# A change to a kernel

A Trainium2 kernel in Tile for eight cores. Each change is traced through the code before it is run; then its result is given, and at the end why.

## The inputs

From the reference program:

~~~python
kernel_name = 'mk_seq_preln_d1_jaxref_r8_4e3b61'
~~~

The reference program's inputs, by name, type and shape, before any split over the cores:

~~~text
L0_attn_in_seq: bfloat16 [16, 256, 128]
L0_attn_t_k: bfloat16 [128, 128]
L0_attn_t_v: bfloat16 [128, 128]
L0_attn_t_q: bfloat16 [128, 128]
L0_attn_W1: bfloat16 [32, 128]
L0_attn_b1: bfloat16 [32]
L0_attn_W2: bfloat16 [128, 32]
L0_attn_b2: bfloat16 [128]
L0_ffn_attn_norm_w: bfloat16 [128]
L0_ffn_ffn_norm_w: bfloat16 [128]
L0_ffn_qkv_w: bfloat16 [128, 1536]
L0_ffn_qkv_b: bfloat16 [1536]
L0_ffn_proj_w: bfloat16 [1024, 128]
L0_ffn_proj_b: bfloat16 [128]
L0_ffn_attn_sink: bfloat16 [16]
L0_ffn_gate_w: bfloat16 [128, 32]
L0_ffn_gate_b: bfloat16 [32]
L0_ffn_W_up: bfloat16 [32, 128, 256]
L0_ffn_W_down: bfloat16 [32, 128, 128]
~~~

## The kernel

This version passes the check below. Parts that the changes do not touch are left out, as marked.

~~~python
import math
from contextlib import ExitStack
import ml_dtypes
import numpy as np
import concourse.bass as bass
import concourse.tile as tile
from concourse import mybir
DT = mybir.dt
F32, F32R, BF, F16 = DT.float32, DT.float32r, DT.bfloat16, DT.float16
AF = mybir.ActivationFunctionType
ALU = mybir.AluOpType
AX = mybir.AxisListType
ET = mybir.EngineType
NT = 16
EPS = 1e-5
CLR = 0.001 * 2.0 / (256 * 128)
NEG = -1.0e30
def input_shard_spec():
    return {}
def _consts():
    dh = 64
    inv = 1.0 / 150000.0 ** (np.arange(0, dh, 2, dtype=np.float32) / dh)
# ... lines 23 to 26 left out
    sg = np.tile(np.array([-1.0, 1.0]), 32)[:, None]
    cc = np.concatenate([cos, -sg * cos], 0)
    ss = np.concatenate([sg * sin, sin], 0)
# ... lines 30 to 36 left out
class Sched:
    LAT = {"PE": 200, "ACT": 200, "DVE": 160, "POOL": 200, "SP": 0}
    SELF = {"PE": 0, "ACT": 160, "DVE": 125, "POOL": 60, "SP": 0}
    def __init__(self, slots):
        self.slots = {c: {i: 0 for i in range(n)} for c, n in slots.items()}
        self.ops, self.held, self.uses = [], {}, {}
    def op(self, key, alts, deps=(), acq=(), rel=(), lat=0):
        if isinstance(alts, tuple):
            alts = [alts]
        o = dict(key=key, alts=alts, deps=[d for d in deps if d], acq=acq, rel=rel, lat=lat, end=None, i=len(self.ops))
        for r in rel:
            self.uses[r] = self.uses.get(r, 0) + 1
        self.ops.append(o)
        return o
    def slot(self, name):
        return self.held[name][1]
    def run(self):
        free = {e: 0 for e in self.LAT}
        todo = list(self.ops)
        last = {}
        while todo:
            cand = []
            for o in todo:
                if any(d["end"] is None for d in o["deps"]):
                    continue
                t0, ok = 0, True
                for c, _ in o["acq"]:
                    f = self.slots[c]
                    if not f:
                        ok = False
                        break
                    t0 = max(t0, min(f.values()))
                if not ok:
                    continue
                for e, dur, fn in o["alts"]:
                    t = max(free[e], t0)
                    for d in o["deps"]:
                        t = max(t, d["end"] + (self.SELF[e] if d["eng"] == e else self.LAT[d["eng"]]) + d["lat"])
                    cand.append((t, o["key"], o["i"], e, dur, fn, o))
            assert cand, "scheduling is stuck"
            t, _, _, e, _, _, _ = min(cand, key=lambda c: c[:3])
            t, _, _, e, dur, fn, o = min((c for c in cand if c[3] == e and c[0] <= t + 40), key=lambda c: c[1:3])
            for c, name in o["acq"]:
                f = self.slots[c]
                k = min(f, key=lambda k: (f[k], k))
                del f[k]
                self.held[name] = (c, k)
            fn()
            o["eng"], o["end"] = e, t + dur
            free[e] = t + dur
            for name in o["rel"]:
                self.uses[name] -= 1
                last[name] = max(last.get(name, 0), t + dur + 150)
                if not self.uses[name]:
                    c, k = self.held[name]
                    self.slots[c][k] = last[name]
            todo.remove(o)
        return free
def kernel(tc, ins, outs):
    nc = tc.nc
    A = {k.replace("L0_attn_", "").replace("L0_ffn_", ""): v for k, v in ins.items()}
    out = outs[0]
    mm = nc.tensor.matmul
    act = nc.scalar.activation
    V = nc.vector
    G = nc.gpsimd
    es = ExitStack()
    with es:
        cst = es.enter_context(tc.sbuf_pool(name="cst", bufs=1))
        wk = es.enter_context(tc.sbuf_pool(name="wk", bufs=2))
        def ct(shape, dt, name):
            return cst.tile(shape, dt, name=name)
# ... lines 109 to 127 left out
        wup = ct([128, 32, 256], BF, "wup")
# ... lines 129 to 135 left out
        x_all = scp.tile([128, 32, 128], BF, name="x_all")
        row = lambda n: A[n].rearrange("(o f) -> o f", o=1)
        def ldx(c0, c1):
            nc.sync.dma_start(out=x_all[:, 2 * c0:2 * c1].rearrange("p (t i) d -> p t i d", i=2), in_=xin[:, c0:c1])
# ... lines 140 to 180 left out
        man.enter_context(tc.manual_schedule(engines={ET.PE, ET.Activation, ET.DVE, ET.Pool}))
        kw = dict(skip_group_check=True)
# ... lines 183 to 194 left out
        idb = ct([128, 128], BF, "idb")
        idh = ct([128, 128], F16, "idh")
        onesr = ct([1, 128], F32R, "onesr")
        def rstd(dst, var, n, c1=1.0, c0=EPS):
            t = wk.tile([128, n], F32, name="rstd_t")
            V.tensor_scalar(t[:], var, c1, c0, op0=ALU.mult, op1=ALU.add)
            G.tensor_tensor(dst, t[:], mhalf[:, 0:n], op=ALU.pow)
        xlT = scp.tile([128, NT, 256], BF, name="xlT")
        zk = scp.tile([128, NT, 4, 128], BF, name="zk")
        wall = scp.tile([128, NT, 160], F32, name="wall")
# ... lines 205 to 209 left out
        KY = ct([128, 256], BF, "KY")
        Ab = [ct([128, 32], BF, f"Ab_{i}") for i in range(2)]
        w2b = [ct([128, 128], BF, f"w2b_{i}") for i in range(2)]
        CC = [ct([128, 353], BF, f"CC_{i}") for i in range(2)]
# ... lines 214 to 219 left out
        with ps1:
            pA = ps1.enter_context(tc.psum_pool(name="pA", bufs=1))
            AB = pA.tile([128, 64], F32, name="AP_")
            AP_ = AB[:, 0:32]
            BP_ = AB[:, 32:64]
            U = pA.tile([128, 161], F32, name="U")
            warm = pA.tile([128, 512], F32, name="warm")
            pav = warm[:, 448:512].rearrange("p (i f) -> p i f", i=2)
            def keep_warm(n=1, w=448, dst=None):
                for _ in range(n):
                    mm((warm if dst is None else dst)[:, 0:w], wz[:, 0:128], wz[:, 0:w], start=True, stop=True)
            ST = {}
            def prep_bn(t, i):
                if i == 0:
                    ST[t] = wk.tile([128, 2, 6], F32, name="st", bufs=3)
                V.bn_stats(ST[t][:, i], x_all[:, 2 * t + i])
            def prep_stats_a(t):
                st = wk.tile([128, 2, 6], F32, name="st", bufs=3)
                for i in range(2):
                    V.bn_stats(st[:, i], x_all[:, 2 * t + i])
                ST[t] = st
            def prep_aggr(t):
                st = ST[t]
                mv = wk.tile([128, 2, 2], F32, name="mv", bufs=3)
                for i in range(2):
                    V.bn_aggr(mv[:, i], st[:, i])
                ST[t] = mv
            def prep_stats_b(t):
                prep_aggr(t)
                prep_var(t)
            def prep_var(t):
                mv = ST[t]
                ve = wk.tile([128, 2], F32, name="ve", bufs=3)
                V.tensor_scalar(ve[:], mv[:, :, 1], 1.0, EPS, op0=ALU.mult, op1=ALU.add)
                ST[t] = (mv, ve)
            def prep_stats(t):
                prep_stats_a(t)
                prep_stats_b(t)
            RS = {}
            def prep_pow(t):
                RS[t] = wk.tile([128, 2], F32, name="rs", bufs=3)
                G.tensor_tensor(RS[t][:], ST[t][1][:], mhalf[:, 0:2], op=ALU.pow)
            def prep_norm(t):
                mv, _ = ST[t]
                x = xl[t % 3]
                if t < 2:
                    for i in range(2):
                        V.tensor_scalar(x[:, i, 1:128], x_all[:, 2 * t + i, 1:128], mv[:, i, 0:1], RS[t][:, i:i + 1], op0=ALU.subtract, op1=ALU.mult)
                    return
                xc = wk.tile([128, 2, 128], BF, name="xc", bufs=3)
                G.tensor_tensor(xc[:], x_all[:, 2 * t:2 * t + 2], mv[:, :, 0:1].broadcast_to([128, 2, 128]), op=ALU.subtract)
                prep_pow(t)
                G.tensor_tensor(x[:, :, 1:128], xc[:, :, 1:128], RS[t][:].unsqueeze(2).broadcast_to([128, 2, 127]), op=ALU.mult)
            def prep_tr_pe(t):
                p = pA.tile([128, 256], BF, name="pZ")
                for i in range(2):
                    nc.tensor.transpose(p[:, 128 * i:128 * i + 128], xl[t % 3][:, i], idb[:])
                return p
            def prep_tr(t):
                p = prep_tr_pe(t)
                V.tensor_copy(xlT[:, t], p[:])
            def prep_pz(t):
                pz = pA.tile([128, 512], F32, name="pZ")
                for i in range(2):
                    mm(pz[:, 256 * i:256 * i + 256], xlT[:, t, 128 * i:128 * i + 128], KY[:], start=True, stop=True)
                return pz
            def prep_zk(t, pz):
                act(zk[:, t, :, 1:128], pz[:].rearrange("p (a b) -> p a b", a=4)[:, :, 1:128], AF.Copy)
            def make_gm(k):
                p = pA.tile([128, 64], F32, name="pGM")
                mm(p[:, 0:32], dWp[:], w2b[k][:, 0:32], start=True, stop=True)
                mm(p[:, 32:64], w2b[k][:], w2b[k][:, 0:32], start=True, stop=True)
                V.tensor_copy(CC[k][:, 289:353], p[:])
            tkf = ct([128, 128], F32, "tkf")
            ck = wk.tile([128, 2], F32, name="ck")
            kq = wk.tile([128, 256], BF, name="kq")
            dW = wk.tile([128, 128], F32, name="dW")
            w1T = wk.tile([128, 32], F32, name="w1T")
# ... lines 298 to 307 left out
            p1 = pA.tile([128, 32], BF, name="pbd")
# ... lines 309 to 320 left out
            pz = pA.tile([128, 512], F32, name="side")
# ... lines 322 to 329 left out
            p1 = pA.tile([128, 128], BF, name="pGM")
# ... lines 331 to 346 left out
            st4 = wk.tile([128, 4, 6], F32, name="st4")
            mv4 = wk.tile([128, 4, 2], F32, name="mv4")
            nm4 = wk.tile([128, 4], F32, name="nm4")
# ... lines 350 to 359 left out
            pst = wk.tile([128, 2, 6], F32, name="pst0")
            SD = {}
            def side_pe(t):
                def bankof():
                    SD["p"] = pA.tile([128, 512], F32, name="side")
                    return SD["p"]
# ... lines 366 to 428 left out
            rs4 = wk.tile([128, 4], F32, name="rs4")
# ... lines 430 to 437 left out
            for t in range(NT):
# ... lines 439 to 441 left out
                pat = pA.tile([128, 512], F32, name="pa")
                mm(pat[0:32, 0:256], Ab[k][:], xlT[:, t], start=True, stop=True)
                act(hT[k][0:32, :], pat[0:32, 0:256], AF.Gelu)
                pbx = pA.tile([128, 512], F32, name="pbd")
# ... lines 446 to 450 left out
                dg = wk.tile([128, 2, 32], F32, name="dg")
# ... lines 452 to 490 left out
                rr = wk.tile([128, 2, 161], BF, name="rr")
# ... lines 492 to 506 left out
                da = wk.tile([128, 2, 32], BF, name="da")
# ... lines 508 to 529 left out
        q2 = atp.tile([128, 2, 16, 256], F32R, name="q2")
        K2 = atp.tile([128, 2, 4, 256], F32R, name="K2")
        x2 = ct([128, 4, 128], F32, "x2")
        h2T = ct([128, 2, 256], F16, "h2T")
        xs = ct([128, 4, 128], F32, "xs")
        cT = [ct([32, 256], BF, f"cT_{b}") for b in range(2)]
        cds = [nc.dram_tensor(f"c_bcast{b}", [32, 256], BF) for b in range(2)]
        ob = ct([128, 4, 128], BF, "ob")
        every = [atp.tile([128, 8, 256], BF, name=f"every{b}") for b in range(2)]
        ov = out.rearrange("(b r) (i p) d -> p r b i d", r=8, p=128)
        NM = [ct([128, 16], F32 if i % 2 else BF, f"nm_{i}") for i in range(4)]
        ESK = [ct([128, 16], F32, f"esk_{i}") for i in range(4)]
        YSB = [ct([128, 1024], F16, f"ysb_{i}") for i in range(4)]
        ps2 = ExitStack()
        with ps2:
            pB = ps2.enter_context(tc.psum_pool(name="pB", bufs=1))
            pO = ps2.enter_context(tc.psum_pool(name="pO", bufs=1))
            ptp = ps2.enter_context(tc.sbuf_pool(name="ptp", bufs=1))
            SC = Sched(dict(bank=7, side=3, pp0=2, pp1=2, pt0=2, pt1=2, t12=2, qf=2, yT=2, s=6, sc=6, a=6, u=4, cb=8))
            T, W = {}, {}
            def bk(name, shape=(128, 512), dt=F32):
                T[name] = pB.tile(list(shape), dt, name=f"bk{SC.slot(name)}")
                return T[name]
            def sb(name, pool, shape, dt, tag):
                T[name] = pool.tile(list(shape), dt, name=f"{tag}_{SC.slot(name)}")
                return T[name]
            def small(name, shape, tag, dt=F32):
                W[name] = wk.tile(list(shape), dt, name=tag, bufs=4)
                return W[name]
            def op(key, eng, dur, deps=(), acq=(), rel=(), lat=0):
                def deco(fn):
                    return SC.op(key, (eng, dur, fn), deps, acq, rel, lat)
                return deco
            hb = lambda b: h1T[:, 256 * b:256 * b + 256]
            def o_q(key, b, h, on_act, dep):
                nb, nq = ("pq", b, h), ("qf", b, h)
                @op(key, "PE", 140, [dep], [("bank", nb), ("side", ("side", b, h))])
                def m():
                    mm(bk(nb, (128, 256))[:], wq2[:, h], hb(b), start=True, stop=True)
                if not on_act:
                    @op(key, "DVE", 396, [m], rel=[nb, ("side", b, h)])
                    def r():
                        V.scalar_tensor_tensor(q2[:, b, h], T[nb][:], cols[:, h:h + 1], tab[:, 0:256], op0=ALU.add, op1=ALU.mult)
                    return r
                @op(key, "ACT", 358, [m], acq=[("qf", nq)], rel=[nb, ("side", b, h)])
                def f():
                    act(sb(nq, ptp, (128, 256), F32, "qf")[:], T[nb][:], AF.Identity, bias=cols[:, h:h + 1])
                @op(key, "POOL", 681, [f], rel=[nq])
                def r():
                    G.tensor_tensor(q2[:, b, h], T[nq][:], tab[:, 0:256], op=ALU.mult)
                return r
            def o_k(key, b, g, dep):
                nb, n1, ns = ("pk", b, g), ("t12", b, g), ("sidek", b, g)
                @op(key, "PE", 270, [dep], [("bank", nb), ("side", ns)])
                def m():
                    pk = bk(nb)
                    mm(pk[:, 0:256], wk3[:, g, 0:2].rearrange("p a b -> p (a b)"), hb(b), start=True, stop=True)
                    mm(pk[:, 256:512], wk3[:, g, 1:3].rearrange("p a b -> p (a b)"), hb(b), start=True, stop=True)
                @op(key, "DVE", 396, [m], [("t12", n1)], rel=[nb, ns])
                def t1():
                    V.scalar_tensor_tensor(sb(n1, ptp, (128, 512), F32, "t12")[:, 0:256], T[nb][:, 0:256], cols[:, 16 + g:17 + g], tab[:, 256:512], op0=ALU.add, op1=ALU.mult)
                @op(key, "DVE", 396, [m, t1], rel=[nb, ns])
                def t2():
                    V.scalar_tensor_tensor(T[n1][:, 256:512], T[nb][:, 256:512], cols[:, 20 + g:21 + g], tab[:, 512:768], op0=ALU.add, op1=ALU.mult)
                @op(key, "POOL", 679, [t1, t2], rel=[n1])
                def r():
                    G.tensor_tensor(K2[:, b, g], T[n1][:, 0:256], T[n1][:, 256:512], op=ALU.add)
                return r
            def o_v(key, tl, dep):
                nb = ("pv", tl)
                @op(key, "PE", 280, [dep], [("bank", nb), ("side", ("sv", tl))])
                def m():
                    pv = bk(nb, (128, 256))
                    mm(pv[:], h1T[:, 128 * tl:128 * tl + 128], wv[:], start=True, stop=False)
                    mm(pv[:], onesr[:, 0:128], bvr[:], start=False, stop=True)
                @op(key, "ACT", 358, [m], rel=[nb, ("sv", tl)])
                def r():
                    act(va[:, tl, :, 0:64], T[nb][:].rearrange("p (g f) -> p g f", g=4), AF.Copy)
                return r
            def o_unit(n, tl, g, qkv, vdep):
                b, i = divmod(tl, 2)
                nk, nh, h0 = 128 * (i + 1), 4 // (i + 1), 4 * g
                npp, npt = ("pp", tl, g), ("pt", tl, g)
                nm = NM[tl]
                ks, ke, kt = 100 * (n - 1), 100 * (n - 1) + 10, 100 * n
                red, banks = [], []
                for j in range(i + 1):
                    nb = ("S", tl, g, j)
                    banks.append(nb)
                    hq = h0 + j * nh
                    @op(ks, "PE", 530, qkv, [("bank", nb)] + ([(f"pp{i}", npp)] if j == 0 else []))
                    def S(nb=nb, hq=hq):
                        p = bk(nb)
                        mm(p[:], idb[:], maskb[:, 512 * i:512 * i + 512], start=True, stop=False, **kw)
                        for h in range(nh):
                            mm(p[:, nk * h:nk * h + nk], q2[:, b, hq + h, 128 * i:128 * i + 128], K2[:, b, g, 0:nk], start=False, stop=(h == nh - 1), **kw)
                    @op(ks, "DVE", 598, [S])
                    def R(nb=nb, hq=hq):
                        V.tensor_reduce(nm[:, hq:hq + nh], T[nb][:].rearrange("p (h k) -> p h k", h=nh), axis=AX.X, op=ALU.max, negate=True)
                    red.append(R)
                @op(ks, "DVE", 73, red)
                def N():
                    V.tensor_tensor(nm[:, h0:h0 + 4], nm[:, h0:h0 + 4], nsink[:, h0:h0 + 4], op=ALU.min)
                @op(ke, "POOL", 148, [N])
                def K():
                    G.tensor_tensor(ESK[tl][:, h0:h0 + 4], sinkb[:, h0:h0 + 4], nm[:, h0:h0 + 4], op=ALU.add)
                exps = []
                if i == 0:
                    @op(ke, "PE", 270, [N])
                    def M():
                        p = T[banks[0]]
                        mm(p[:].rearrange("p (h k) -> p h k", h=4), idb[:], nm[:, h0:h0 + 4].unsqueeze(2).broadcast_to([128, 4, 128]), start=False, stop=True, **kw)
                    @op(ke, "ACT", 478, [M, tabd], rel=[banks[0]])
                    def E():
                        pp = sb(npp, ptp, (128, 4, 128), F16, "pp0")
                        act(pp[:].rearrange("p h k -> p (h k)"), T[banks[0]][:], AF.Exp)
                    exps.append(E)
                else:
                    for j in range(2):
                        @op(ke, "ACT", 716, [N, tabd] + exps, rel=[banks[j]])
                        def E(j=j):
                            if j == 0:
                                sb(npp, ptp, (128, 4, 256), F16, "pp1")
                            for h in range(2):
                                act(T[npp][:, 2 * j + h], T[banks[j]][:, 256 * h:256 * h + 256], AF.Exp, bias=nm[:, h0 + 2 * j + h:h0 + 2 * j + h + 1])
                        exps.append(E)
                @op(kt + 30, "ACT", 97, [K, tabd])
                def X():
                    act(ESK[tl][:, h0:h0 + 4], ESK[tl][:, h0:h0 + 4], AF.Exp)
                nb = ("ptb", tl, g)
                @op(kt, "PE", 270 * (i + 1), exps, [("bank", nb), (f"pt{i}", npt)], rel=[npp])
                def Tr():
                    pt = bk(nb, (128, 512 * (i + 1)), F16)
                    for h in range(4):
                        for j in range(i + 1):
                            c = (h * (i + 1) + j) * 128
                            nc.tensor.transpose(pt[:, c:c + 128], T[npp][:, h, 128 * j:128 * j + 128], idh[:])
                @op(kt, "ACT", 478 + 426 * i, [Tr], rel=[nb])
                def C():
                    act(sb(npt, ptp, (128, 512 * (i + 1)), F16, f"ptS{i}")[:], T[nb][:], AF.Copy)
                ny = ("py", tl, g)
                @op(kt + 20, "PE", 140 * (i + 1), [C] + vdep, [("bank", ny)], rel=[npt])
                def Pv():
                    py = bk(ny, (128, 4, 65))
                    for h in range(4):
                        for j in range(i + 1):
                            c = (h * (i + 1) + j) * 128
                            mm(py[:, h], T[npt][:, c:c + 128], va[:, 2 * b + j, g], start=(j == 0), stop=(j == i))
                @op(kt + 20, "DVE", 73, [Pv, X])
                def D1():
                    V.tensor_tensor(small(ny, (128, 4), "dn")[:], T[ny][:, :, 64], ESK[tl][:, h0:h0 + 4], op=ALU.add)
                @op(kt + 20, "DVE", 94, [D1])
                def D2():
                    V.reciprocal(W[ny][:], W[ny][:])
                @op(kt + 20, "DVE", 335, [D2], rel=[ny])
                def D3():
                    V.tensor_tensor(YSB[tl][:, 256 * g:256 * g + 256].rearrange("p (h f) -> p h f", h=4), T[ny][:, :, 0:64], W[ny][:].unsqueeze(2).broadcast_to([128, 4, 64]), op=ALU.mult)
                return D3, exps + [X]
            def o_tail(key, tl, ys, ud):
# ... lines 689 to 692 left out
                def a():
                    py = bk(nb, (128, 1024), F16)
                    for c in range(8):
                        nc.tensor.transpose(py[:, 128 * c:128 * c + 128], YSB[tl][:, 128 * c:128 * c + 128], idh[:])
                    sb(ny, ptp, (128, 1024), F16, "yT")
                ev = []
                for j in range(2):
                    def c_act(j=j):
                        act(T[ny][:, 512 * j:512 * j + 512], T[nb][:, 512 * j:512 * j + 512], AF.Copy)
                    def c_dve(j=j):
                        V.tensor_copy(T[ny][:, 512 * j:512 * j + 512], T[nb][:, 512 * j:512 * j + 512])
                    ev.append(SC.op(key, [("ACT", 478, c_act), ("DVE", 598, c_dve)] if j else [("ACT", 478, c_act)], [a], rel=[nb]))
                @op(key, "PE", 640, ev, [("bank", nm)], rel=[ny])
                def m():
                    po = bk(nm, (128, 128))
                    mm(po[:], onesb[:, 0:128], rows[:, 0:128], start=True, stop=False)
                    for c in range(8):
                        mm(po[:], T[ny][:, 128 * c:128 * c + 128], projw[:, c], start=False, stop=(c == 7))
                @op(key, "DVE", 202, [m, ud], rel=[nm])
                def x():
                    V.tensor_tensor(x2[:, tl], T[nm][:], u[:, tl], op=ALU.add)
                @op(key, "ACT", 300, [x])
                def sq():
                    act(hn[:, tl], x2[:, tl], AF.Square, accum_out=small(("ss", tl), (128, 1), "ss")[:])
                @op(key, "DVE", 70, [sq])
                def ms():
                    V.tensor_scalar(small(("ms", tl), (128, 1), "ms")[:], W["ss", tl][:], 1.0 / 128, EPS, op0=ALU.mult, op1=ALU.add)
                @op(key, "POOL", 560, [ms])
                def pw():
                    G.tensor_tensor(small(("rs", tl), (128, 1), "rs3")[:], W["ms", tl][:], mhalf[:, 0:1], op=ALU.pow)
                @op(key, "DVE", 196, [pw])
                def h():
                    V.tensor_scalar(hn[:, tl], x2[:, tl], W["rs", tl][:], None, op0=ALU.mult)
                @op(key, "PE", 280, [h], [("bank", nh)])
                def t():
                    nc.tensor.transpose(bk(nh, (128, 128))[:], hn[:, tl], idf[:])
                @op(key, "ACT", 230, [t], rel=[nh])
                def h2():
                    act(h2T[:, b, tok], T[nh][:], AF.Copy, scale=cols[:, 25:26])
                @op(key, "PE", 100, [h2], [("bank", ng)])
                def gm():
                    pg = bk(ng, (128, 32))
                    mm(pg[:], h2T[:, b, tok], gatew[:], start=True, stop=False)
                    mm(pg[:], onesb[:, 0:128], rows[:, 128:160], start=False, stop=True)
                @op(key, "DVE", 98, [gm])
                def tp():
                    V.max(small(("top", tl), (128, 8), "top")[:], T[ng][:])
                @op(key, "DVE", 100, [tp])
                def lo():
                    V.tensor_scalar(small(("lo", tl), (128, 32), "lo")[:], T[ng][:], W["top", tl][:, 3:4], NEG, op0=ALU.is_lt, op1=ALU.mult)
                @op(key, "DVE", 100, [lo], rel=[ng])
                def su():
                    V.scalar_tensor_tensor(small(("sub", tl), (128, 32), "sub")[:], T[ng][:], W["top", tl][:, 0:1], W["lo", tl][:], op0=ALU.subtract, op1=ALU.add)
# ... lines 746 to 748 left out
                    def ex():
                        act(W["sub", tl][:], W["sub", tl][:], AF.Exp, accum_out=small(sm, (128, 1), "sm")[:])
                else:
                    @op(key, "ACT", 110, [su])
                    def th():
                        act(W["sub", tl][:], W["sub", tl][:], AF.Tanh, scale=0.5)
                    @op(key, "DVE", 80, [th])
                    def de():
                        V.tensor_scalar(W["lo", tl][:], W["sub", tl][:], -1.0, 1.0, op0=ALU.mult, op1=ALU.add)
                    @op(key, "DVE", 250, [de])
                    def dr():
                        V.reciprocal(W["lo", tl][:], W["lo", tl][:])
                    @op(key, "DVE", 160, [dr])
                    def ex():
                        V.scalar_tensor_tensor(W["sub", tl][:], W["sub", tl][:], 1.0, W["lo", tl][:], op0=ALU.add, op1=ALU.mult, accum_out=small(sm, (128, 1), "sm")[:])
                @op(key, "DVE", 70, [ex])
                def rc():
                    V.reciprocal(W[sm][:], W[sm][:])
                @op(key, "DVE", 80, [rc])
                def cw():
                    V.tensor_scalar(W["sub", tl][:], W["sub", tl][:], W[sm][:], None, op0=ALU.mult)
                @op(key, "PE", 150, [cw], [("bank", nct)])
                def ct_():
                    nc.tensor.transpose(bk(nct, (32, 128))[:], W["sub", tl][:], idf[:])
                @op(key, "DVE", 200, [ct_], rel=[nct])
                def cc():
                    V.tensor_copy(cT[b][:, tok], T[nct][:])
                return dict(x=x, h2=h2, cc=cc, ex=ex)
            def o_weights(key, b, tails):
                ops = {"h2": [t["h2"] for t in tails]}
                ccs = [t["cc"] for t in tails]
                @op(key, "SP", 400, ccs, lat=1900)
                def dm():
                    nc.sync.dma_start(out=cds[b][:, :], in_=cT[b][:])
                for e0 in range(8):
                    ncb = ("cb", b, e0)
                    if b and e0 < 2:
                        ev = []
                        for j in range(2):
                            np_ = ("pcb", e0, j)
                            @op(key + e0, "PE", 280, ccs, [("bank", np_)] + ([("cb", ncb)] if j == 0 else []))
                            def pb(e0=e0, j=j, np_=np_):
                                p = bk(np_)
                                for q in range(2):
                                    e = 4 * e0 + 2 * j + q
                                    mm(p[:, 256 * q:256 * q + 256], idb[0:32, e:e + 1].broadcast_to([32, 128]), cT[b][:], start=True, stop=True)
                            @op(key + e0, "ACT", 478, [pb] + ev, rel=[np_])
                            def cp(j=j, np_=np_, ncb=ncb):
                                if j == 0:
                                    sb(ncb, ptp, (128, 4, 256), BF, "cb")
                                act(T[ncb][:, 2 * j:2 * j + 2].rearrange("p a b -> p (a b)"), T[np_][:], AF.Copy)
                            ev.append(cp)
                        ops["cb", e0] = cp
                        continue
                    @op(key + e0, "SP", 800, [dm], [("cb", ncb)], lat=2300)
                    def cb(e0=e0, ncb=ncb):
                        nc.sync.dma_start(out=sb(ncb, ptp, (128, 4, 256), BF, "cb")[:], in_=cds[b][4 * e0:4 * e0 + 4, :].flatten().partition_broadcast(128))
                    ops["cb", e0] = cb
                @op(key + 200, "POOL", 679, [t["x"] for t in tails])
                def xo():
                    G.tensor_tensor(xs[:, 2 * b:2 * b + 2], x1[:, 2 * b:2 * b + 2], x2[:, 2 * b:2 * b + 2], op=ALU.add)
                ops["xs"] = xo
                return ops
            ACC = {}
            def o_expert(key, b, e, gt, barrier, prev):
                nb, ns, nsc, na, ncb = ("up", b, e), ("s", b, e), ("sc", b, e), ("a", b, e), ("cb", b, e // 4)
                @op(key, "PE", 266, gt["h2"] + [gt["cb", e // 4]], [("bank", nb)])
                def up():
                    pu = bk(nb, (128, 2, 256))
                    mm(pu[:, 1], wup[:, e, 128:256], h2T[:, b], start=True, stop=True)
                    mm(pu[:, 0], wup[:, e, 0:128], h2T[:, b], start=True, stop=True)
                @op(key, "ACT", 264, [up] + barrier, [("s", ns)])
                def si():
                    act(sb(ns, ptp, (128, 256), BF, "s")[:], T[nb][:, 1], AF.Silu)
                def cmul(eng):
                    eng.tensor_tensor(sb(nsc, ptp, (128, 256), BF, "sc")[:], T[ns][:], T[ncb][:, e % 4], op=ALU.mult)
                c = SC.op(key, [("POOL", 625, lambda: cmul(G)), ("DVE", 202, lambda: cmul(V))], [si, gt["cb", e // 4]], [("sc", nsc)], rel=[ns, ncb])
                if e % 2:
                    nu = ("u", b, e)
                    @op(key, "ACT", 264, [si], [("u", nu)], rel=[nb])
                    def eu():
                        act(sb(nu, ptp, (128, 256), BF, "ub")[:], T[nb][:, 0], AF.Copy)
                    @op(key, "DVE", 202, [c, eu], [("a", na)], rel=[nu, nsc])
                    def m():
                        V.tensor_tensor(sb(na, ptp, (128, 256), BF, "a")[:], T[nu][:], T[nsc][:], op=ALU.mult)
                else:
                    @op(key, "DVE", 335, [c, up], [("a", na)], rel=[nb, nsc])
                    def m():
                        V.tensor_tensor(sb(na, ptp, (128, 256), BF, "a")[:], T[nb][:, 0], T[nsc][:], op=ALU.mult)
                @op(key, "PE", 140, [m] + prev, rel=[na])
                def dn():
                    if e == 0:
                        ACC[b] = pO.tile([128, 2, 128], F32, name="pO")
                        mm(ACC[b][:].rearrange("p a b -> p (a b)"), zerob[:, 0:128], zerob[:, 0:256], start=True, stop=False, **kw)
                    for i in range(2):
                        mm(ACC[b][:, i], T[na][:, 128 * i:128 * i + 128], wdn[:, e], start=False, stop=(e == 31 and i == 1), **kw)
                return dn
            def o_out(key, b, dn, gt):
                @op(key, "DVE", 335, [dn, gt["xs"]])
                def o():
                    V.tensor_tensor(ob[:, 2 * b:2 * b + 2], ACC[b][:], xs[:, 2 * b:2 * b + 2], op=ALU.add)
                return o
            def gather(b):
                with tc.collective(replica_groups=[list(range(8))], shared_outs=[every[b][:]], sems=1) as cc:
                    (recv,) = cc.sems
                    cc.remote_dma_broadcast_einops(every[b][:], ob[:, 2 * b:2 * b + 2].rearrange("p a b -> p (a b)"), remote_sem=recv, repeat="R p f -> S p R f")
                    cc.wait_inc(recv, 16, acquire=[every[b][:]])
                for i in range(2):
                    nc.sync.dma_start(out=ov[:, :, b, i], in_=every[b][:, :, 128 * i:128 * i + 128])
            def o_x1(key, b):
                ng, np_ = ("pg", "x1"), ("po", "x1")
                xc = slice(256 * b, 256 * b + 256)
                @op(key, "PE", 140, [], [("bank", ng)])
                def pg():
                    mm(bk(ng, (32, 256))[:], bo[:, b], xloT[:, xc], start=True, stop=True)
                @op(key, "ACT", 264, [pg], rel=[ng])
                def gl():
                    act(hqT[0:32, xc], T[ng][:], AF.Gelu)
                @op(key, "ACT", 1380, [gl])
                def tb():
                    act(tiny[:], wz[0:1, 0:1], AF.Exp)
                @op(key, "PE", 400, [gl], [("bank", np_)])
                def po():
                    p = bk(np_, (128, 2, 128))
                    for i in range(2):
                        c = 256 * b + 128 * i
                        mm(p[:, i], xloT[:, c:c + 128], tqT[:], start=True, stop=False)
                        mm(p[:, i], hqT[:, c:c + 128], w2o[:, b], start=False, stop=True)
                @op(key, "DVE", 335, [po], rel=[np_])
                def x():
                    V.tensor_tensor(x1[:, 2 * b:2 * b + 2], T[np_][:], x0o[:, 2 * b:2 * b + 2], op=ALU.add)
                return x, tb
            def o_h1(key, b, dep):
                @op(key, "DVE", 404, [dep])
                def st():
                    s_ = small(("pst", b), (128, 2, 6), "pst")
                    for i in range(2):
                        V.bn_stats(s_[:, i], x1[:, 2 * b + i])
                @op(key, "DVE", 150, [st])
                def ag():
                    v = P2mv[b]
                    for i in range(2):
                        V.bn_aggr(v[:, i], W["pst", b][:, i])
                @op(key, "DVE", 150, [ag])
                def ev():
                    v = P2mv[b]
                    V.tensor_scalar(P2tv[b][:, 0:2], v[:, :, 1], 1.0 + EPS, EPS * EPS, op0=ALU.mult, op1=ALU.add)
                    V.tensor_scalar(P2tv[b][:, 2:4], v[:, :, 1], 1.0, EPS, op0=ALU.mult, op1=ALU.add)
                @op(key, "POOL", 664, [ev])
                def pw():
                    G.tensor_tensor(P2rs[b][:, 0:2], P2tv[b][:, 0:2], mhalf[:, 0:2], op=ALU.pow)
                hs = []
                for i in range(2):
                    @op(key, "DVE", 196, [pw])
                    def h(i=i):
                        V.tensor_scalar(hn[:, 2 * b + i], x1[:, 2 * b + i], P2mv[b][:, i, 0:1], P2rs[b][:, i:i + 1], op0=ALU.subtract, op1=ALU.mult)
                    hs.append(h)
                nb = ("h1", b)
                @op(key, "PE", 540, hs, [("bank", nb)])
                def t():
                    p = bk(nb, (128, 256))
                    for i in range(2):
                        nc.tensor.transpose(p[:, 128 * i:128 * i + 128], hn[:, 2 * b + i], idf[:])
                @op(key, "ACT", 358, [t], rel=[nb])
                def r():
                    act(hb(b), T[nb][:], AF.Copy, scale=cols[:, 24:25])
                return r, pw
            def o_u(key, b, dep):
                uc = xlc[:, 2 * b:2 * b + 2]
                @op(key, "POOL", 664, [dep])
                def pw():
                    G.tensor_tensor(P2rs[b][:, 2:4], P2tv[b][:, 2:4], mhalf[:, 0:2], op=ALU.pow)
                @op(key, "POOL", 679, [dep, pw])
                def a():
                    G.tensor_tensor(uc, x1[:, 2 * b:2 * b + 2], P2mv[b][:, :, 0:1].broadcast_to([128, 2, 128]), op=ALU.subtract)
                @op(key, "POOL", 679, [a])
                def r():
                    G.tensor_tensor(u[:, 2 * b:2 * b + 2], uc, P2rs[b][:, 2:4].unsqueeze(2).broadcast_to([128, 2, 128]), op=ALU.mult)
                return r
# ... lines 928 to 964 left out
~~~

## The check

Each version is built for the chip and then run in the instruction-level simulator with its race detector on. The run must end, and the outputs must be finite and agree with the reference within bounds. A version can fail by a data race, a semaphore race, a deadlock, NaN or inf, wrong values, a read of memory that it has not written, or a refusal by the build. The simulator fills memory that was never written with NaN and refuses most reads of bytes that still belong to an earlier tile. Tile gives a tile its slot at its first write; tiles of one tag take their slots in the order in which the code first writes them, while other ready work may be reordered; a deadlock over slots is found when the kernel is built.

## Change 1, to the kernel above

~~~diff
--- before.py
+++ after.py
@@ -49,7 +49,15 @@
         self.ops.append(o)
         return o
     def slot(self, name):
-        return self.held[name][1]
+        return self.held[name][1][0]
+    def ready(self, c):
+        if c == "full":
+            r = [r for r in (self.ready("bank"), self.ready("half2")) if r]
+            return min(r) if r else None
+        c, n = ("half", 2) if c == "half2" else (c, 1)
+        f = self.slots[c]
+        ks = sorted(f, key=lambda k: (f[k], k))[0:n]
+        return (f[ks[-1]], c, ks) if len(ks) == n else None
     def run(self):
         free = {e: 0 for e in self.LAT}
         todo = list(self.ops)
@@ -61,11 +69,11 @@
                     continue
                 t0, ok = 0, True
                 for c, _ in o["acq"]:
-                    f = self.slots[c]
-                    if not f:
+                    f = self.ready(c)
+                    if f is None:
                         ok = False
                         break
-                    t0 = max(t0, min(f.values()))
+                    t0 = max(t0, f[0])
                 if not ok:
                     continue
                 for e, dur, fn in o["alts"]:
@@ -77,10 +85,10 @@
             t, _, _, e, _, _, _ = min(cand, key=lambda c: c[:3])
             t, _, _, e, dur, fn, o = min((c for c in cand if c[3] == e and c[0] <= t + 40), key=lambda c: c[1:3])
             for c, name in o["acq"]:
-                f = self.slots[c]
-                k = min(f, key=lambda k: (f[k], k))
-                del f[k]
-                self.held[name] = (c, k)
+                _, c, ks = self.ready(c)
+                for k in ks:
+                    del self.slots[c][k]
+                self.held[name] = (c, ks)
             fn()
             o["eng"], o["end"] = e, t + dur
             free[e] = t + dur
@@ -88,8 +96,9 @@
                 self.uses[name] -= 1
                 last[name] = max(last.get(name, 0), t + dur + 150)
                 if not self.uses[name]:
-                    c, k = self.held[name]
-                    self.slots[c][k] = last[name]
+                    c, ks = self.held[name]
+                    for k in ks:
+                        self.slots[c][k] = last[name]
             todo.remove(o)
         return free
 def kernel(tc, ins, outs):
@@ -537,18 +546,20 @@
         ob = ct([128, 4, 128], BF, "ob")
         every = [atp.tile([128, 8, 256], BF, name=f"every{b}") for b in range(2)]
         ov = out.rearrange("(b r) (i p) d -> p r b i d", r=8, p=128)
-        NM = [ct([128, 16], F32 if i % 2 else BF, f"nm_{i}") for i in range(4)]
+        NM = [ct([128, 16], BF, f"nm_{i}") for i in range(4)]
+        NMF = {i: ct([128, 16], F32, f"nmf_{i}") for i in (1, 3)}
         ESK = [ct([128, 16], F32, f"esk_{i}") for i in range(4)]
         YSB = [ct([128, 1024], F16, f"ysb_{i}") for i in range(4)]
         ps2 = ExitStack()
         with ps2:
             pB = ps2.enter_context(tc.psum_pool(name="pB", bufs=1))
-            pO = ps2.enter_context(tc.psum_pool(name="pO", bufs=1))
             ptp = ps2.enter_context(tc.sbuf_pool(name="ptp", bufs=1))
-            SC = Sched(dict(bank=7, side=3, pp0=2, pp1=2, pt0=2, pt1=2, t12=2, qf=2, yT=2, s=6, sc=6, a=6, u=4, cb=8))
+            BANKS = 5
+            SC = Sched(dict(bank=BANKS, half=16 - 2 * BANKS, side=5, pp0=2, pp1=2, pt0=2, pt1=2, t12=2, qf=2, yT=2, s=6, sc=6, a=6, u=4, cb=8))
             T, W = {}, {}
             def bk(name, shape=(128, 512), dt=F32):
-                T[name] = pB.tile(list(shape), dt, name=f"bk{SC.slot(name)}")
+                cls, ks = SC.held[name]
+                T[name] = pB.tile(list(shape), dt, name=f"{cls}{ks[0]}")
                 return T[name]
             def sb(name, pool, shape, dt, tag):
                 T[name] = pool.tile(list(shape), dt, name=f"{tag}_{SC.slot(name)}")
@@ -563,7 +574,7 @@
             hb = lambda b: h1T[:, 256 * b:256 * b + 256]
             def o_q(key, b, h, on_act, dep):
                 nb, nq = ("pq", b, h), ("qf", b, h)
-                @op(key, "PE", 140, [dep], [("bank", nb), ("side", ("side", b, h))])
+                @op(key, "PE", 140, [dep], [("half", nb), ("side", ("side", b, h))])
                 def m():
                     mm(bk(nb, (128, 256))[:], wq2[:, h], hb(b), start=True, stop=True)
                 if not on_act:
@@ -597,7 +608,7 @@
                 return r
             def o_v(key, tl, dep):
                 nb = ("pv", tl)
-                @op(key, "PE", 280, [dep], [("bank", nb), ("side", ("sv", tl))])
+                @op(key, "PE", 280, [dep], [("half", nb), ("side", ("sv", tl))])
                 def m():
                     pv = bk(nb, (128, 256))
                     mm(pv[:], h1T[:, 128 * tl:128 * tl + 128], wv[:], start=True, stop=False)
@@ -606,11 +617,18 @@
                 def r():
                     act(va[:, tl, :, 0:64], T[nb][:].rearrange("p (g f) -> p g f", g=4), AF.Copy)
                 return r
+            def CDVE(n):
+                return n >= 13
+            def NALT(n):
+                return 2
+            def MST(n):
+                return n >= 8
             def o_unit(n, tl, g, qkv, vdep):
                 b, i = divmod(tl, 2)
                 nk, nh, h0 = 128 * (i + 1), 4 // (i + 1), 4 * g
                 npp, npt = ("pp", tl, g), ("pt", tl, g)
-                nm = NM[tl]
+                mst = i == 0 or MST(n)
+                nm = (NM if mst else NMF)[tl]
                 ks, ke, kt = 100 * (n - 1), 100 * (n - 1) + 10, 100 * n
                 red, banks = [], []
                 for j in range(i + 1):
@@ -627,23 +645,24 @@
                     def R(nb=nb, hq=hq):
                         V.tensor_reduce(nm[:, hq:hq + nh], T[nb][:].rearrange("p (h k) -> p h k", h=nh), axis=AX.X, op=ALU.max, negate=True)
                     red.append(R)
-                @op(ks, "DVE", 73, red)
-                def N():
-                    V.tensor_tensor(nm[:, h0:h0 + 4], nm[:, h0:h0 + 4], nsink[:, h0:h0 + 4], op=ALU.min)
+                def sinkmin(eng):
+                    eng.tensor_tensor(nm[:, h0:h0 + 4], nm[:, h0:h0 + 4], nsink[:, h0:h0 + 4], op=ALU.min)
+                N = SC.op(ks, [("DVE", 73, lambda: sinkmin(V)), ("POOL", 148, lambda: sinkmin(G))][0:NALT(n)], red)
                 @op(ke, "POOL", 148, [N])
                 def K():
                     G.tensor_tensor(ESK[tl][:, h0:h0 + 4], sinkb[:, h0:h0 + 4], nm[:, h0:h0 + 4], op=ALU.add)
                 exps = []
-                if i == 0:
-                    @op(ke, "PE", 270, [N])
-                    def M():
-                        p = T[banks[0]]
-                        mm(p[:].rearrange("p (h k) -> p h k", h=4), idb[:], nm[:, h0:h0 + 4].unsqueeze(2).broadcast_to([128, 4, 128]), start=False, stop=True, **kw)
-                    @op(ke, "ACT", 478, [M, tabd], rel=[banks[0]])
-                    def E():
-                        pp = sb(npp, ptp, (128, 4, 128), F16, "pp0")
-                        act(pp[:].rearrange("p h k -> p (h k)"), T[banks[0]][:], AF.Exp)
-                    exps.append(E)
+                if mst:
+                    for j in range(i + 1):
+                        @op(ke, "PE", 270, [N])
+                        def M(j=j):
+                            mm(T[banks[j]][:].rearrange("p (h k) -> p h k", h=nh), idb[:], nm[:, h0 + j * nh:h0 + j * nh + nh].unsqueeze(2).broadcast_to([128, nh, nk]), start=False, stop=True, **kw)
+                        @op(ke, "ACT", 478, [M, tabd] + exps, rel=[banks[j]])
+                        def E(j=j):
+                            if j == 0:
+                                sb(npp, ptp, (128, 4, nk), F16, f"pp{i}")
+                            act(T[npp][:, j * nh:j * nh + nh].rearrange("p h k -> p (h k)"), T[banks[j]][:], AF.Exp)
+                        exps.append(E)
                 else:
                     for j in range(2):
                         @op(ke, "ACT", 716, [N, tabd] + exps, rel=[banks[j]])
@@ -657,18 +676,22 @@
                 def X():
                     act(ESK[tl][:, h0:h0 + 4], ESK[tl][:, h0:h0 + 4], AF.Exp)
                 nb = ("ptb", tl, g)
-                @op(kt, "PE", 270 * (i + 1), exps, [("bank", nb), (f"pt{i}", npt)], rel=[npp])
+                @op(kt, "PE", 270 * (i + 1), exps, [("bank" if i else "half", nb), (f"pt{i}", npt)], rel=[npp])
                 def Tr():
                     pt = bk(nb, (128, 512 * (i + 1)), F16)
                     for h in range(4):
                         for j in range(i + 1):
                             c = (h * (i + 1) + j) * 128
                             nc.tensor.transpose(pt[:, c:c + 128], T[npp][:, h, 128 * j:128 * j + 128], idh[:])
-                @op(kt, "ACT", 478 + 426 * i, [Tr], rel=[nb])
-                def C():
-                    act(sb(npt, ptp, (128, 512 * (i + 1)), F16, f"ptS{i}")[:], T[nb][:], AF.Copy)
+                def evict(dve):
+                    o = sb(npt, ptp, (128, 512 * (i + 1)), F16, f"ptS{i}")
+                    if dve:
+                        V.tensor_copy(o[:], T[nb][:])
+                    else:
+                        act(o[:], T[nb][:], AF.Copy)
+                C = SC.op(kt, [("ACT", 478 + 426 * i, lambda: evict(False))] + ([("DVE", 598 + 532 * i, lambda: evict(True))] if CDVE(n) else []), [Tr], rel=[nb])
                 ny = ("py", tl, g)
-                @op(kt + 20, "PE", 140 * (i + 1), [C] + vdep, [("bank", ny)], rel=[npt])
+                @op(kt + 20, "PE", 140 * (i + 1), [C] + vdep, [("half", ny)], rel=[npt])
                 def Pv():
                     py = bk(ny, (128, 4, 65))
                     for h in range(4):
@@ -702,7 +725,7 @@
                     def c_dve(j=j):
                         V.tensor_copy(T[ny][:, 512 * j:512 * j + 512], T[nb][:, 512 * j:512 * j + 512])
                     ev.append(SC.op(key, [("ACT", 478, c_act), ("DVE", 598, c_dve)] if j else [("ACT", 478, c_act)], [a], rel=[nb]))
-                @op(key, "PE", 640, ev, [("bank", nm)], rel=[ny])
+                @op(key, "PE", 640, ev, [("half", nm)], rel=[ny])
                 def m():
                     po = bk(nm, (128, 128))
                     mm(po[:], onesb[:, 0:128], rows[:, 0:128], start=True, stop=False)
@@ -714,22 +737,22 @@
                 @op(key, "ACT", 300, [x])
                 def sq():
                     act(hn[:, tl], x2[:, tl], AF.Square, accum_out=small(("ss", tl), (128, 1), "ss")[:])
-                @op(key, "DVE", 70, [sq])
+                @op(key, "POOL", 120, [sq])
                 def ms():
-                    V.tensor_scalar(small(("ms", tl), (128, 1), "ms")[:], W["ss", tl][:], 1.0 / 128, EPS, op0=ALU.mult, op1=ALU.add)
+                    G.tensor_scalar(small(("ms", tl), (128, 1), "ms")[:], W["ss", tl][:], 1.0 / 128, EPS, op0=ALU.mult, op1=ALU.add)
                 @op(key, "POOL", 560, [ms])
                 def pw():
                     G.tensor_tensor(small(("rs", tl), (128, 1), "rs3")[:], W["ms", tl][:], mhalf[:, 0:1], op=ALU.pow)
-                @op(key, "DVE", 196, [pw])
-                def h():
-                    V.tensor_scalar(hn[:, tl], x2[:, tl], W["rs", tl][:], None, op0=ALU.mult)
-                @op(key, "PE", 280, [h], [("bank", nh)])
+                def nrm(eng):
+                    eng.tensor_scalar(hn[:, tl], x2[:, tl], W["rs", tl][:], None, op0=ALU.mult)
+                h = SC.op(key, [("DVE", 196, lambda: nrm(V)), ("POOL", 380, lambda: nrm(G))], [pw])
+                @op(key, "PE", 280, [h], [("half", nh)])
                 def t():
                     nc.tensor.transpose(bk(nh, (128, 128))[:], hn[:, tl], idf[:])
                 @op(key, "ACT", 230, [t], rel=[nh])
                 def h2():
                     act(h2T[:, b, tok], T[nh][:], AF.Copy, scale=cols[:, 25:26])
-                @op(key, "PE", 100, [h2], [("bank", ng)])
+                @op(key, "PE", 100, [h2], [("half", ng)])
                 def gm():
                     pg = bk(ng, (128, 32))
                     mm(pg[:], h2T[:, b, tok], gatew[:], start=True, stop=False)
@@ -767,12 +790,10 @@
                 @op(key, "DVE", 80, [rc])
                 def cw():
                     V.tensor_scalar(W["sub", tl][:], W["sub", tl][:], W[sm][:], None, op0=ALU.mult)
-                @op(key, "PE", 150, [cw], [("bank", nct)])
+                @op(key, "PE", 150, [cw], [("half", nct)])
                 def ct_():
                     nc.tensor.transpose(bk(nct, (32, 128))[:], W["sub", tl][:], idf[:])
-                @op(key, "DVE", 200, [ct_], rel=[nct])
-                def cc():
-                    V.tensor_copy(cT[b][:, tok], T[nct][:])
+                cc = SC.op(key, [("DVE", 200, lambda: V.tensor_copy(cT[b][:, tok], T[nct][:])), ("ACT", 230, lambda: act(cT[b][:, tok], T[nct][:], AF.Copy))], [ct_], rel=[nct])
                 return dict(x=x, h2=h2, cc=cc, ex=ex)
             def o_weights(key, b, tails):
                 ops = {"h2": [t["h2"] for t in tails]}
@@ -812,14 +833,19 @@
             ACC = {}
             def o_expert(key, b, e, gt, barrier, prev):
                 nb, ns, nsc, na, ncb = ("up", b, e), ("s", b, e), ("sc", b, e), ("a", b, e), ("cb", b, e // 4)
-                @op(key, "PE", 266, gt["h2"] + [gt["cb", e // 4]], [("bank", nb)])
+                @op(key, "PE", 266, gt["h2"] + [gt["cb", e // 4]], [("full", nb)])
                 def up():
-                    pu = bk(nb, (128, 2, 256))
-                    mm(pu[:, 1], wup[:, e, 128:256], h2T[:, b], start=True, stop=True)
-                    mm(pu[:, 0], wup[:, e, 0:128], h2T[:, b], start=True, stop=True)
+                    cls, ks = SC.held[nb]
+                    if cls == "bank":
+                        pu = bk(nb, (128, 2, 256))
+                        T[nb] = [pu[:, 0], pu[:, 1]]
+                    else:
+                        T[nb] = [pB.tile([128, 256], F32, name=f"half{k}")[:] for k in ks]
+                    mm(T[nb][1], wup[:, e, 128:256], h2T[:, b], start=True, stop=True)
+                    mm(T[nb][0], wup[:, e, 0:128], h2T[:, b], start=True, stop=True)
                 @op(key, "ACT", 264, [up] + barrier, [("s", ns)])
                 def si():
-                    act(sb(ns, ptp, (128, 256), BF, "s")[:], T[nb][:, 1], AF.Silu)
+                    act(sb(ns, ptp, (128, 256), BF, "s")[:], T[nb][1], AF.Silu)
                 def cmul(eng):
                     eng.tensor_tensor(sb(nsc, ptp, (128, 256), BF, "sc")[:], T[ns][:], T[ncb][:, e % 4], op=ALU.mult)
                 c = SC.op(key, [("POOL", 625, lambda: cmul(G)), ("DVE", 202, lambda: cmul(V))], [si, gt["cb", e // 4]], [("sc", nsc)], rel=[ns, ncb])
@@ -827,24 +853,24 @@
                     nu = ("u", b, e)
                     @op(key, "ACT", 264, [si], [("u", nu)], rel=[nb])
                     def eu():
-                        act(sb(nu, ptp, (128, 256), BF, "ub")[:], T[nb][:, 0], AF.Copy)
+                        act(sb(nu, ptp, (128, 256), BF, "ub")[:], T[nb][0], AF.Copy)
                     @op(key, "DVE", 202, [c, eu], [("a", na)], rel=[nu, nsc])
                     def m():
                         V.tensor_tensor(sb(na, ptp, (128, 256), BF, "a")[:], T[nu][:], T[nsc][:], op=ALU.mult)
                 else:
                     @op(key, "DVE", 335, [c, up], [("a", na)], rel=[nb, nsc])
                     def m():
-                        V.tensor_tensor(sb(na, ptp, (128, 256), BF, "a")[:], T[nb][:, 0], T[nsc][:], op=ALU.mult)
-                @op(key, "PE", 140, [m] + prev, rel=[na])
+                        V.tensor_tensor(sb(na, ptp, (128, 256), BF, "a")[:], T[nb][0], T[nsc][:], op=ALU.mult)
+                @op(key, "PE", 140, [m] + prev, [("bank", "acc")] if e == 0 and b == 0 else [], rel=[na])
                 def dn():
                     if e == 0:
-                        ACC[b] = pO.tile([128, 2, 128], F32, name="pO")
+                        ACC[b] = bk("acc", (128, 2, 128))
                         mm(ACC[b][:].rearrange("p a b -> p (a b)"), zerob[:, 0:128], zerob[:, 0:256], start=True, stop=False, **kw)
                     for i in range(2):
                         mm(ACC[b][:, i], T[na][:, 128 * i:128 * i + 128], wdn[:, e], start=False, stop=(e == 31 and i == 1), **kw)
                 return dn
             def o_out(key, b, dn, gt):
-                @op(key, "DVE", 335, [dn, gt["xs"]])
+                @op(key, "DVE", 335, [dn, gt["xs"]], rel=["acc"])
                 def o():
                     V.tensor_tensor(ob[:, 2 * b:2 * b + 2], ACC[b][:], xs[:, 2 * b:2 * b + 2], op=ALU.add)
                 return o
@@ -858,7 +884,7 @@
             def o_x1(key, b):
                 ng, np_ = ("pg", "x1"), ("po", "x1")
                 xc = slice(256 * b, 256 * b + 256)
-                @op(key, "PE", 140, [], [("bank", ng)])
+                @op(key, "PE", 140, [], [("half", ng)])
                 def pg():
                     mm(bk(ng, (32, 256))[:], bo[:, b], xloT[:, xc], start=True, stop=True)
                 @op(key, "ACT", 264, [pg], rel=[ng])
@@ -867,7 +893,7 @@
                 @op(key, "ACT", 1380, [gl])
                 def tb():
                     act(tiny[:], wz[0:1, 0:1], AF.Exp)
-                @op(key, "PE", 400, [gl], [("bank", np_)])
+                @op(key, "PE", 400, [gl], [("half", np_)])
                 def po():
                     p = bk(np_, (128, 2, 128))
                     for i in range(2):
@@ -904,7 +930,7 @@
                         V.tensor_scalar(hn[:, 2 * b + i], x1[:, 2 * b + i], P2mv[b][:, i, 0:1], P2rs[b][:, i:i + 1], op0=ALU.subtract, op1=ALU.mult)
                     hs.append(h)
                 nb = ("h1", b)
-                @op(key, "PE", 540, hs, [("bank", nb)])
+                @op(key, "PE", 540, hs, [("half", nb)])
                 def t():
                     p = bk(nb, (128, 256))
                     for i in range(2):
~~~

### Trace

1. The diff, hunk by hunk.
 - `Sched.slot`, `ready`, `run`: a held slot becomes `(class, [indices])`. `"half2"` takes two halves; `"full"` takes a bank or two halves.
 - `NM` becomes BF for all four tiles; `NMF` adds two F32 tiles of 64 bytes per partition.
 - Pool `pO` goes. `BANKS = 5`, `half=16 - 2 * BANKS` (six), `side=5`. `bk` now names tags `bank0..4` and `half0..5`.
 - `o_q`, `o_v`: from bank to half.
 - `o_unit`: `sinkmin` on DVE or Pool, the `mst` path, `Tr` on half when `i == 0`, `evict` on ACT or DVE, `Pv` on half.
 - `o_tail`: `nm`, `nh`, `ng`, `nct` on half; `ms` on Pool; `nrm` and `cc` with two engines.
 - `o_expert`: `up` on `"full"`, `T[nb]` a list of two APs, accumulator as `("bank", "acc")`, released by `o_out`.
 - `o_x1`, `o_h1`: half.

2. Scheduler arithmetic. `ready("half")` sorts by free time and returns `(time, "half", [k])`. `ready("full")` compares tuples by time, then class name, and returns the smaller. In `run`, `_, c, ks = self.ready(c)` rebinds `c` to the real class, and the release loop gives every `k` back to `self.slots[c]`. `sb` calls `slot`, which returns `held[name][1][0]`, an integer. Tags such as `qf_0` keep their form. No index is lost here.

3. Who writes the new `T[nb]`? `up` sets a list in both branches: `[pu[:, 0], pu[:, 1]]`, or two half tiles. The readers `T[nb][1]` in `si` and `T[nb][0]` in `eu` and `m` match, each `[128, 256]`. Both are written by matmuls with `start=True` before being read through Tile's tracking. Closed.

4. The accumulator. `acc` is acquired once, at `e == 0 and b == 0`, and carries two `rel` entries, one per `o_out`. `uses["acc"]` reaches 0 only after the second, so the bank stays held across both halves of the batch. For `b = 1`, `bk("acc", ...)` makes a second tile of the same tag, and its first write comes from `dn` at `e == 0`. Whether the printed dependencies put the first `o_out` before that `dn` depends on the driver lines left out. Left open, without weight.

5. The `mst` path at `i = 1`: `nh = 2`, `nk = 256`. `M` writes 2 × 256 = 512 columns into `banks[j]`, the same bank that `S` opened with the mask matmul, with `start=False`. The bits of all 512 columns are set by that mask matmul, so `-max` is added. `nm[:, h0 + j * nh : ...]` covers heads 0–1, then 2–3. `E` creates `pp1` at `j == 0`, and `E` at `j == 1` depends on it through `exps`. At `n < 8` with `i = 1`, `nm` is the F32 `NMF`, the dtype that odd tiles had before, and serves as the bias. Values are consistent.

6. Engines. `sinkmin` on Pool touches `nm` and `nsink`; `ms` and `nrm` touch `hn`, `x2`, `W`: all SBUF as declared, with no PSUM operand among the printed ones (`hn` and `nsink` are declared in left-out lines, but PE already transposes `hn`, and Pool already takes `sinkb`, the neighbour of `nsink`). The evictions from PSUM use only ACT or DVE, which the Trainium skill's PSUM page allows. Closed.

7. PSUM space. Before: seven `bk` tags and one `pO`, eight tags of up to 2048 bytes, exactly 8 banks = 16 KiB per partition. After: five `bank` tags and six `half` tags in `pB`, with `bufs=1`. Does this fit? The constant `16 - 2 * BANKS` counts half-banks: 5 × 2 + 6 = 16 units of 1024 bytes. It is only right if a half tile really takes 1024 bytes and two can share a bank.

8. First reading: a PSUM tile is padded to one bank, and same-tag tiles share a slot. Then eleven tags take 11 × 2048 = 22528 bytes against 16384. The phase-one pool agrees with this rule: its printed tags `AP_`, `U`, `warm`, `pZ`, `pGM`, `pbd`, `side`, `pa` number eight, although `AP_` needs only 256 bytes.

9. Second reading, in case halves are packed unpadded. Sizes per partition:
 - `pq`, `pv`, `h1`, `pg`: 256 × 4 = 1024 bytes.
 - `ptb` at `i = 0`: 512 × 2 = 1024 bytes.
 - `po` in `o_tail` 512, `nh` 512, `ng` 128, `nct` 512 bytes.
 - `py`: `bk(ny, (128, 4, 65))` in F32 is 4 × 65 × 4 = 1040 bytes, and `Pv` now acquires `("half", ny)`.
 A slot is sized to the largest tile of its tag. One half tag that ever holds a `py` is 1040 bytes: 5 × 2048 + 5 × 1024 + 1040 = 16400, which is 16 bytes over 16384. If all six hold one: 10240 + 6240 = 16480, 96 over. Every unit runs a `Pv`, so at least one half tag does hold it.

10. Could the 1040-byte tile be harmless some other way? `D1` reads `T[ny][:, :, 64]` and `D3` reads columns 0 to 63 of each head, so all 260 columns are needed. The fourth head covers bytes 780 to 1039, past a half bank. The Trainium skill's PSUM page limits one matmul output to one bank; a 1040-byte tile starting at byte 1024 of a bank would end at 2064, across its edge. No printed line shrinks the shape.

11. Remaining places, briefly. If halves did share a bank, ACT reading one half while PE writes the other would meet the collision rule of the PSUM page, which goes by bank and quadrant, not by address. Interleaved accumulation does not arise, since each half-bank group opens and closes inside one op. `cT` written by ACT is BF from PSUM into SBUF, legal. SBUF growth is 128 bytes per partition for `NMF`, less the 64 bytes saved by turning two `NM` tiles to BF: small.

12. Weighing. The PSUM sum is over the limit both with bank padding (22528 bytes) and without it (at least 16400 bytes), on every schedule, and pool allocation is settled before anything is simulated. The possible bank collision comes only after a build. The forecast is a refusal at build for lack of PSUM space.

Verdict before the run: the build refuses it (chance of passing: 6 in 100).

### Result

The version was refused by the build.

~~~text
AssertionError: tensor_tensor on nc.gpsimd: min with in0 dt.bfloat16, in1 dt.float32 and out dt.bfloat16 has no Pool-engine datapath: with a floating-point out the Pool engine runs only pow, or add, subtract and mult on floating-point inputs (neuron-cc: NCC_IBIR766 "the Pool engine only supports pow/add/subtract/mult for float TensorTensor", or NCC_IXCG966 / NCC_IXCG083 when in0 is a 32- or 64-bit integer); use nc.vector.tensor_tensor
~~~

## Trying a fix

The message refuses a `tensor_tensor` on `nc.gpsimd`: `min`, in0 bfloat16, in1 float32, out bfloat16. In a `tensor_tensor`, floating-point output leaves the Pool engine only pow, add, subtract and mult. The change replaced the VectorE op `N` by `sinkmin(eng)` and offered it to both engines; `NALT(n)` returns 2, so the slice `[0:NALT(n)]` keeps the Pool alternative. Once the scheduler picks Pool, `sinkmin(G)` passes bfloat16 `nm` with `nsink`, likely the float32 in1. Step 6 looked only at where the operands lie. The F32 `NMF` would not help, since its output is floating point too. One repair gives `N` an engine that has min in a `tensor_tensor`; VectorE ran it before. Returning 1 from `NALT` does that for every unit. The other printed Pool calls use add, subtract, mult or pow.

~~~diff
--- before.py
+++ after.py
@@ -621,5 +621,5 @@
                 return n >= 13
             def NALT(n):
-                return 2
+                return 1
             def MST(n):
                 return n >= 8
~~~

Every `sinkmin` is now traced on VectorE, whose mixed-dtype min the earlier kernel already used, so this message goes. The schedule shifts, but no slot is added. The larger risk was hidden: eleven PSUM tags need 22528 bytes with bank padding against 16384, and even unpadded a 1040-byte `py` in a half tag puts the sum over. That refusal probably comes next, so a pass is unlikely. Chance of passing: 8 in 100.

The patched version was refused by the build.

~~~text
ValueError: Not enough space for pool "pB" with 22 kb per partition, max_allocated=0 in MemoryType.PSUM. There was 8 banks left
Pool allocated at kernel.py:555
~~~

### A second try, on top of the first

The first fault is gone: tracing got past `sinkmin`, and the PSUM refusal that it hid now shows. Pool `pB` asks for 22 kb per partition with 8 banks left, 16 kb. With `bufs=1` each tag here takes a whole 2 kb bank, however little its tile needs. `BANKS = 5` gives tags `bank0` to `bank4`, and `half=16 - 2 * BANKS` gives `half0` to `half5`: 11 × 2 = 22. Steps 7 and 8 found this sum. The fault is the count, which gives two half tags one bank. One repair is to hold the tags to eight. `half=8 - BANKS` gives three, so 5 + 3 = 8. Slicing shared banks would not hold `py`, 1040 bytes, nor the F16 `ptb` without a reinterpreting view. The second class, `"full"` and the accumulator inside `pB` stay.

~~~diff
--- before.py
+++ after.py
@@ -556,5 +556,5 @@
             ptp = ps2.enter_context(tc.sbuf_pool(name="ptp", bufs=1))
             BANKS = 5
-            SC = Sched(dict(bank=BANKS, half=16 - 2 * BANKS, side=5, pp0=2, pp1=2, pt0=2, pt1=2, t12=2, qf=2, yT=2, s=6, sc=6, a=6, u=4, cb=8))
+            SC = Sched(dict(bank=BANKS, half=8 - BANKS, side=5, pp0=2, pp1=2, pt0=2, pt1=2, t12=2, qf=2, yT=2, s=6, sc=6, a=6, u=4, cb=8))
             T, W = {}, {}
             def bk(name, shape=(128, 512), dt=F32):
~~~

Eight tags of one bank each fill the 16 kb exactly, and every half tile, `py` included, has a bank to itself, so no neighbour can collide or clear its written-bits. `"full"` still finds two halves among three. The new risk is that fewer slots reorder the schedule: `scheduling is stuck`, or an order across the two `acc` tiles that the left-out driver does not guard. Halves other than those that `up` takes are released by ops that wait for no further half, which makes sticking unlikely. Chance of passing: 77 in 100.

The patched version passed the check.

The pass confirms that eight tags fit `pB` and that three half slots leave no stuck schedule in this run. The patch cures both refusals for the check; the patched version was not run on a chip. It gives up the Pool alternative of `N` and the packing of two halves into one bank. An `up` that `"full"` serves with two halves now occupies two whole banks, which is correct but takes one bank more than the tiles need.

## Why change 1 failed

The first rule comes from the message of the build: in a `tensor_tensor` with a floating-point output, Pool runs only pow, or add, subtract and mult on floating-point inputs. `Sched.run` calls `fn()` while the kernel is being built. After a reduction on DVE, the DVE candidate becomes ready 125 later and the Pool one 160 later, so Pool can be picked, for example where DVE is busy. Before the change `N` was `V.tensor_tensor`, so `min` stayed on DVE.

The second rule is about space. Every PSUM tag in a pool with `bufs=1` takes at least one whole bank, however small its tiles, and the pools open together have eight banks. Before the change, seven `bk` tags and the `pO` tag filled exactly eight. The refused 22 kb is the sum with padding; unpadded tags would need about 16 kb.

On a chip. The build refuses this version, so no program exists and nothing reaches a chip.

The trace in hindsight. The forecast of a build refusal was right, but the first message had another cause than the one it gave: steps 7 to 10 and 12 blame PSUM space, while that message names a Pool `min`.

Step 6 decided the miss. It looked only at memories ("all SBUF as declared") and ended "Closed"; `ALU.min` with these dtypes is refused on Pool.

Step 12, "a refusal at build for lack of PSUM space", is false as the first failure, yet true of the version after the first try. That run bears out step 8: 11 × 2048 = 22528 bytes, the 22 kb of the message. The unpadded reading of step 9 recounts as 10240 + 5120 + 1040 = 16400, but it is not how the build allocates.

Step 4's doubt about `acc` rested on left-out driver lines; the patched version passed with those lines unchanged.

To carry over. When a change offers an elementwise operation to Pool as a second engine, check the ALU operation and the operand dtypes against what Pool runs, as well as the memory each operand is in. Count PSUM in whole banks, over every tag and its `bufs`, and do not let one fault that has been found end the search for others.
